# A change to a kernel

A Trainium2 kernel in raw Bass. Each change is traced through the code before it is run; then its result is given, and at the end why.

## The inputs

From the reference program:

~~~python
kernel_name = 'mk_seq_postln_d1_jaxref_r8_4c31f8'
~~~

The reference program's inputs, by name, type and shape:

~~~text
L0_attn_x: float32 [4, 512, 128]
L0_attn_Wd_q_w: float32 [128, 64]
L0_attn_Wd_q_b: float32 [64]
L0_attn_Wu_q_w: float32 [64, 128]
L0_attn_Wu_q_b: float32 [128]
L0_attn_Wq_r_w: float32 [64, 128]
L0_attn_Wq_r_b: float32 [128]
L0_attn_Wk_r_w: float32 [128, 128]
L0_attn_Wk_r_b: float32 [128]
L0_attn_Wd_kv_w: float32 [128, 64]
L0_attn_Wd_kv_b: float32 [64]
L0_attn_Wu_k_w: float32 [64, 128]
L0_attn_Wu_k_b: float32 [128]
L0_attn_Wu_v_w: float32 [64, 128]
L0_attn_Wu_v_b: float32 [128]
L0_attn_Wo_w: float32 [128, 128]
L0_attn_Wo_b: float32 [128]
L0_ffn_Wqkv: float32 [6, 128, 3072]
L0_ffn_q_scale: float32 [6, 64]
L0_ffn_k_scale: float32 [6, 64]
L0_ffn_Wo: float32 [6, 1024, 128]
L0_ffn_ln_g: float32 [6, 128]
L0_ffn_ln_b: float32 [6, 128]
L0_ffn_W1: float32 [6, 128, 682]
L0_ffn_b1: float32 [6, 682]
L0_ffn_W2: float32 [6, 341, 128]
L0_ffn_b2: float32 [6, 128]
~~~

## The kernel

This version passes the check below. Parts that the changes do not touch are left out, as marked.

~~~python
from contextlib import ExitStack
import numpy as np
import concourse.bass as bass
from concourse import mybir
F32 = mybir.dt.float32
BF16 = mybir.dt.bfloat16
ACT = mybir.ActivationFunctionType
ALU = mybir.AluOpType
AX = mybir.AxisListType
B, S, D = 4, 512, 128
NT = S // 128
H = 16
HD = D // H
LAT = 64
SCORE_SCALE = 1.0 / float(np.sqrt(np.float32(H + LAT + LAT)))
DEPTH = 6
DH = 64
HP = H // 2
W = 32
QK_SCALE = 8.0
FI = int(D * 4 * 2 / 3)
FC = [min(128, FI - c) for c in range(0, FI, 128)]
EPS = 1e-5
NIT = DEPTH * B
TERMS = 9
ROWS = TERMS * HD
class Uses:
    def __init__(self, per_turn):
        self.per_turn, self.n, self.in_loop = per_turn, 0, 0
    def enter_loop(self, turn):
        self.in_loop, self.entered = turn * self.per_turn, self.n
    def leave_loop(self, turns):
        assert self.n == self.entered + self.per_turn
        self.n, self.in_loop = self.entered + turns * self.per_turn, 0
    def now(self):
        return self.in_loop + self.n
    def next(self):
        n = self.n
        self.n += 1
        return self.in_loop + n, n
def dense_attention(nc, a, keep):
    q_parts = nc.dram_tensor("q_parts", [B, 3, HD, H, S], BF16, kind="Internal").ap()
    k_parts = nc.dram_tensor("k_parts", [B, 3, HD, H, S], BF16, kind="Internal").ap()
    m_parts = nc.dram_tensor("m_parts", [3, H * NT, 128], BF16, kind="Internal").ap()
    with ExitStack() as c:
        def sb(name, shape, dt=F32):
            return c.enter_context(nc.sbuf_tensor(name, shape, dt))
        def sem(name):
            return c.enter_context(nc.semaphore(name))
# ... lines 50 to 66 left out
        V = sb("V", [128, NT, H, 32])
# ... lines 68 to 71 left out
        P = sb("P", [128, 2, 4, NT, S])
# ... lines 73 to 80 left out
        ps_d = [c.enter_context(nc.psum_tensor(f"ps_d{i}", [128, S], F32)) for i in range(2)]
        ps_a = [c.enter_context(nc.psum_tensor(f"ps_a{i}", [128, 2, S], F32)) for i in range(2)]
        ps_pv = c.enter_context(nc.psum_tensor("ps_pv", [128, S], F32))
        ps_m = c.enter_context(nc.psum_tensor("ps_m", [128, S], F32))
# ... lines 85 to 109 left out
        G = H // 4
        ND, NA, NM = 7 + H * NT + 1, 2 + 2 * H + 2, 2 * G
        CH = 2 + 2 * G + G + 1
# ... lines 113 to 138 left out
        def group(b, g, back):
            return b + (g - back) // G, (g - back) % G
        @block.sync
        def _(sp):
            def load_x(b, dst, done):
                sp.dma_start(dst[:], a["x"][bass.ds(b, 1), :, :].rearrange("o (t p) d -> p (o t) d", p=128)).then_inc(done, 16)
            def store_parts(b, k):
                sp.wait_ge(s_part, 2 * b + k + 1)
                scr = (q_parts, k_parts)[k]
                sp.dma_start(scr[bass.ds(b, 1)].rearrange("o a d h s -> (o d h) a s"), part[:, k]).then_inc(s_scr[k], 16)
            def stack(b, g):
                h = slice(4 * g, 4 * g + 4)
                if g == 0:
                    for k in range(2):
                        sp.wait_ge(s_scr[k], 16 * (b + 1))
                if not (isinstance(b, int) and b == 0):
                    sp.wait_ge(pv_full, G * (b - 1) + g + 1)
                for pa in range(3):
                    src = q_parts[bass.ds(b, 1), pa, :, h, :].rearrange("o d h s -> o d (h s)").broadcast_to([3, HD, 4 * S])
                    sp.dma_start(Q9[24 * pa:24 * pa + 24, h, :], src).then_inc(s_stack[g], 16)
                    src = k_parts[bass.ds(b, 1), :, :, h, :].rearrange("o b d h s -> (o b d) (h s)")
                    sp.dma_start(K9[24 * pa:24 * pa + 24, h, :], src).then_inc(s_stack[g], 16)
            def negmax_rows(b, g):
                sp.wait_ge(s_nmp, G * b + g + 1)
                sp.dma_start(m_parts[:, 16 * g:16 * g + 16, :].rearrange("a r q -> r a q"), nm_part[:]).then_inc(s_nscr, 16)
                sp.wait_ge(s_nscr, 16 * (G * b + g + 1))
                sp.dma_start(Q9[ROWS:ROWS + 3, 4 * g:4 * g + 4, :],
                             m_parts[:, 16 * g:16 * g + 16, :].rearrange("a (h t) q -> a h (t q)", h=4)).then_inc(s_nrow[g], 16)
            load_x(0, x_b, s_x)
            sp.dma_start(keep.ident[:], a["ident"]).then_inc(s_ident, 16)
            for dst, src in ((wA, a["wA"]), (bcol, a["bcol"]), (wU, a["wU"])):
                sp.dma_start(dst[:], src).then_inc(s_wp, 16)
            sp.dma_start(rope[:], a["rope"]).then_inc(s_w, 16)
            sp.dma_start(wO[:], a["wO"]).then_inc(s_w, 16)
            sp.dma_start(brow[:], a["brow"].rearrange("(o r) n -> o r n", o=1).broadcast_to([128, 2, 128])).then_inc(s_w, 16)
            store_parts(0, 0)
            store_parts(0, 1)
            sp.wait_ge(s_const, 4)
            stack(0, 0)
            def body(b, old, cur, new):
                for g in range(G):
                    if g == 0 and new:
                        sp.wait_ge(s_part, 2 * (b + 1))
                        load_x(b + 1, x_b, s_x)
                    if g < G - 1 and cur:
                        stack(b, g + 1)
                    if g == 0 and old:
                        negmax_rows(b - 1, G - 1)
                    if g > 0 and cur:
                        negmax_rows(b, g - 1)
                    if g in (1, 2) and new:
                        store_parts(b + 1, g - 1)
                    if g == 2 and old:
                        sp.wait_ge(s_stats, NT * (b - 1) + 1)
                        load_x(b - 1, x_r, s_xr)
                    if g == G - 1 and new:
                        stack(b + 1, 0)
            turns(sp, body, [])
        @block.gpsimd
        def _(pool):
            nc.gpsimd.memset(V[:], 0.0).then_inc(s_const, 1)
            nc.gpsimd.memset(K9[:], 1.0).then_inc(s_const, 1)
            nc.gpsimd.memset(keep.half[:], -0.5).then_inc(s_const, 1)
            pool.wait_ge(s_const, 3)
            nc.gpsimd.memset(V[:, :, :, HD:HD + 1], 1.0).then_inc(s_const, 1)
            pool.sem_inc(s_x1, 1)
            def body(b, old, cur, new):
                if new:
                    split(pool, nc.gpsimd, b + 1, 0)
                    split(pool, nc.gpsimd, b + 1, 1)
                if cur:
                    pool.wait_ge(s_vnext, b + 1)
                    if old:
                        pool.wait_ge(pv_full, G * b)
                    pool.sem_inc(s_waited, 1)
                    nc.gpsimd.tensor_copy(V[:, :, :, 0:HD], v_next[:]).then_inc(s_v, 1)
                if old:
                    pool.wait_ge(s_var, b)
                    nc.gpsimd.tensor_tensor(rstd[:], mv[:, :, 1], keep.half[:, 0:NT], ALU.pow).then_inc(s_rstd, 1)
                    pool.wait_ge(s_y, NT * b)
                    pool.sem_inc(s_waited, 1)
                    nc.gpsimd.tensor_copy(keep.x1[:, bass.ds((b - 1) * NT, NT), :], y[:]).then_inc(s_x1, 1)
            turns(pool, body, [])
        @block.tensor
        def _(pe):
            ud, ua, um = Uses(ND), Uses(NA), Uses(NM)
            def bank_d():
                n, bank = ud.next()
                pe.wait_ge(d_free, n + 1)
                return ps_d[bank % 2]
            def bank_a():
                n, bank = ua.next()
                pe.wait_ge(a_free, n + 1)
                return ps_a[bank % 2]
            def bank_m():
                n, _ = um.next()
                pe.wait_ge(m_free, n + 1)
                return ps_m
# ... lines 237 to 243 left out
            def project_latents():
                pe.wait_ge(a_free, ua.now() + 2)
                nc.tensor.matmul(bank_a()[:, 0, :], wA[:, 0, :], xT[:], start=True, stop=True).then_inc(a_full, 1)
                return ua.now() + 2
# ... lines 248 to 252 left out
            def project_v():
                ps = bank_d()
                for t in range(NT):
                    last = nc.tensor.matmul(ps[:, 128 * t:128 * t + 128], lat[kl, 128 * t:128 * t + 128], wU[kl, 1, :],
                                            start=True, stop=True)
                last.then_inc(d_full, 1)
            def max_scores(h, tiles):
                for t in tiles:
                    nc.tensor.matmul(bank_d()[:], Q9[0:ROWS, h, 128 * t:128 * t + 128], K9[0:ROWS, h, :],
                                     start=True, stop=True).then_inc(d_full, 1)
# ... lines 263 to 319 left out
            def body(b, old, cur, new):
                for g in range(G):
                    there = (old, cur)
                    exps, values, maxima = (there[g >= back] for back in (2, 3, 1))
                    (be, ge), (bv, gv), (_, gm) = (group(b, g, back) for back in (2, 3, 1))
                    maxima_written, exps_written = ud.now() + 2, ua.now() + 2
                    if cur:
                        pe.wait_ge(s_stack[g], 96 * (b + 1))
                    if exps:
                        pe.wait_ge(s_nrow[ge], 16 * (be + 1))
                    for j in range(8):
                        i, u = j // 2, j % 2
                        if cur:
                            max_scores(4 * g + i, (2 * u, 2 * u + 1))
                        if exps:
                            exp_scores(4 * ge + i, u)
                        if j == 0 and maxima:
                            transpose_negmax(gm, maxima_written)
                        if j in values_at and values:
                            sum_values(bv, gv, values_at.index(j), exps_written)
                        if new:
                            if (g, j) == (0, 0):
                                project_x(b + 1)
                            if (g, j) == (0, 2):
                                copied = project_latents()
                            if g < 2 and j >= 5:
                                project_q_or_k(g, j - 5, copied)
                            if (g, j) == (3, 7):
                                project_v()
                        if old:
                            if (g, j) == (3, 1):
                                output_copied = transpose_output()
                            if (g, j) == (3, 3):
                                project_output(output_copied)
                    if values:
                        transpose_values(bv, gv)
                if old:
                    transpose_y(b - 1)
            turns(pe, body, [ud, ua, um])
        @block.scalar
        def _(act):
            ua = Uses(NA)
            act.preload_act_table(ACT.Exp)
            act.sem_inc(a_free, 2)
            act.sem_inc(pv_free, 1)
            def full():
                n, bank = ua.next()
                act.wait_ge(a_full, n + 1)
                return ps_a[bank % 2]
            def take_x():
                nc.scalar.copy(xT[:], full()[:, 0, :]).then_inc(a_free, 1)
            def take_latents():
                nc.scalar.activation(lat[:], full()[:, 0, :], ACT.Identity, bias=bcol[:, 0:1]).then_inc(a_free, 1)
            take_x()
            act.wait_ge(s_wp, 16 * 3)
            take_latents()
            def body(b, old, cur, new):
                for g in range(G):
                    there = (old, cur)
                    exps, values = there[g >= 2], there[g >= 3]
                    (_, ge), (bv, gv) = group(b, g, 2), group(b, g, 3)
                    for j in range(8):
                        i, u = j // 2, j % 2
                        if exps:
                            nc.scalar.activation(P[:, ge % 2, i, 2 * u:2 * u + 2, :], full()[:], ACT.Exp,
                                                 scale=SCORE_SCALE).then_inc(a_free, 1)
                        if j == values_at[-1] and values:
                            act.wait_ge(pv_full, G * bv + gv + 1)
                            nc.scalar.copy(pv_sb[:], ps_pv[:]).then_inc(pv_free, 1)
                        if new:
                            if (g, j) == (0, 0):
                                take_x()
                            if (g, j) == (0, 2):
                                take_latents()
                        if old and (g, j) == (3, 1):
                            nc.scalar.copy(oT[:], full()[:, 0, :]).then_inc(a_free, 1)
                if old:
                    nc.scalar.copy(keep.xF[:, bass.ds((b - 1) * S, S)], full()[:, 0, :]).then_inc(a_free, 1)
            turns(act, body, [ua])
# ... lines 399 to 406 left out
            def full():
                n, bank = ud.next()
                dve.wait_ge(d_full, n + 1)
                return ps_d[bank % 2]
            def full_m():
                n, _ = um.next()
                dve.wait_ge(m_full, n + 1)
                return ps_m
            def then(ins):
                n, _ = chain.next()
                ins.then_inc(s_dve, 1)
                dve.wait_ge(s_dve, n + 1)
            def rotate(b, k, n):
                bias = 1 + 3 * k
                if n < 2:
                    part_of = (t_cos, t_sin)[n]
                    nc.vector.scalar_tensor_tensor(part_of[:], full()[:], bcol[:, bias + 1 + n:bias + 2 + n], rope[:, n, :],
                                                   ALU.add, ALU.mult).then_inc(d_free, 1)
                if n == 1:
                    dve.wait_ge(d_free, ud.now() + 2)
                    then(nc.vector.tensor_tensor(t_cos[:], t_cos[:], t_sin[:], ALU.add))
                if n == 2:
                    if not (isinstance(b, int) and b == 0):
                        dve.wait_ge(s_part, 2 * (b - 1) + k + 1)
                    nc.vector.scalar_tensor_tensor(qk_f[:, k, :], full()[:], bcol[:, bias:bias + 1], t_cos[:], ALU.add, ALU.add).then_inc(d_free, 1)
                    dve.wait_ge(d_free, ud.now() + 2)
                    dve.sem_inc(s_qk, 1)
            def take_v(b):
                if not (isinstance(b, int) and b == 0):
                    dve.wait_ge(s_v, b)
                nc.vector.tensor_tensor(v_next[:], full()[:].rearrange("p (t h d) -> p t h d", t=NT, h=H),
                                        brow[:, 0:1, :].rearrange("p o (h d) -> p o h d", h=H).broadcast_to([128, NT, H, HD]),
                                        ALU.add).then_inc(d_free, 1)
                dve.wait_ge(d_free, ud.now() + 2)
                dve.sem_inc(s_vnext, 1)
            def maxima(h, tiles):
                for t in tiles:
                    nc.vector.tensor_reduce(negmax[:, h, t:t + 1], full()[:], AX.X, ALU.max, negate=True).then_inc(d_free, 1)
# ... lines 445 to 483 left out
            def body(b, old, cur, new):
                for g in range(G):
                    there = (old, cur)
                    split, values = there[g >= 1], there[g >= 3]
                    (bm, gm), (_, gv) = group(b, g, 1), group(b, g, 3)
                    for j in range(8):
                        i, u = j // 2, j % 2
                        if cur:
                            maxima(4 * g + i, (2 * u, 2 * u + 1))
                        if j == 0 and split:
                            split_negmax(bm, gm)
                        if new:
                            if g < 2 and j >= 5:
                                rotate(b + 1, g, j - 5)
                            if (g, j) == (3, 7):
                                take_v(b + 1)
                        if old:
                            if (g, j) == (3, 3):
                                sum_and_stats(b - 1)
                            if (g, j) == (3, 5):
                                normalise(b - 1)
                    if values:
                        divide(gv)
            turns(dve, body, [ud, um, chain])
def local_layers(nc, a, keep):
    with ExitStack() as c:
        def sb(name, shape, dt=F32):
            return c.enter_context(nc.sbuf_tensor(name, shape, dt))
        def sem(name):
            return c.enter_context(nc.semaphore(name))
        wqk = sb("wqk", [128, 2 * H * DH])
        wv = sb("wv", [128, 2, HP * DH])
        wo = sb("wo", [128, HP, D])
        w1 = sb("w1", [128, 2 * FI])
        w2 = sb("w2", [128, len(FC), D])
        cols = sb("cols", [128, 9])
        scales = sb("scales", [128, 4 * DH])
        tab = sb("tab", [128, NT, 4 * DH])
        mask_f = sb("mask_f", [128, 2, 2 * W])
        mask = sb("mask_bf", [128, 2, 8, 2 * W], BF16)
        ident_b = sb("ident_b", [128, 128], BF16)
        xs = sb("xs", [128, W + S])
        qk = sb("qk", [128, 2 * H, DH])
        sq = sb("sq", [128, 2 * H, DH])
        rcos = sb("rcos", [128, 2 * H, DH])
        rot = sb("rot", [128, 2 * H, DH])
        rsin = sb("rsin", [128, 2 * H, DH])
        ss = sb("ss", [128, 2 * H])
        rn = sb("rn", [128, 2 * H])
        st = sb("scaled_tab", [128, 4 * DH])
        qT = sb("qT", [128, HP, S])
        kT = sb("kT", [128, HP, W + S])
        V = sb("Vw", [128, S // W, HP, DH + 1])
        P = sb("Pl", [128, 2, 8, 2 * W])
        ss_max = sb("ss_max", [128, 8])
        PT = sb("PT", [128, 2, 4, 128])
        rden = sb("rden_l", [128, 2, 4])
        o = sb("o_l", [128, 2, 4, 2, DH])
        oT = sb("oT", [128, HP, S])
        xs2 = sb("xs2", [128, S])
        stats = sb("stats", [128, NT, 6])
        mv = sb("mv", [128, NT, 2])
        rstd = sb("rstd", [128, NT])
        xn = sb("xn", [128, NT, D])
        xnT = sb("xnT", [128, S])
        gate = sb("gate", [128, len(FC), S])
        hid = sb("hid", [128, len(FC), S])
        ps_p = [c.enter_context(nc.psum_tensor(f"ps_p{i}", [128, S], F32)) for i in range(2)]
        ps_t = [c.enter_context(nc.psum_tensor(f"ps_t{i}", [128, S], F32)) for i in range(2)]
        ps_s = c.enter_context(nc.psum_tensor("ps_s", [128, 8, 2 * W], F32))
        ps_o = c.enter_context(nc.psum_tensor("ps_o", [128, 2, S], F32))
        ps_f = c.enter_context(nc.psum_tensor("ps_f", [128, S], F32))
        s_c = sem("b_const_loaded")
        s_init = sem("b_init")
        s_initv = sem("b_init_vector")
        ld = {n: sem("ld_" + n) for n in ("wqk", "scales", "wv", "wo", "cols", "w1", "w2")}
        ready = {n: sem("ready_" + n) for n in ld}
        tab_made = sem("tab_made")
        p_full, p_free = sem("ps_p_full"), sem("ps_p_free")
        t_full, t_free = sem("ps_t_full"), sem("ps_t_free")
        f_full, f_free = sem("ps_f_full"), sem("ps_f_free")
        s_full, max_done, sub_done, exp_done = sem("scores_done"), sem("max_done"), sem("sub_done"), sem("exp_done")
        pv_done, rden_done, o_done = sem("pv_done"), sem("rden_done"), sem("o_done")
        xs_done = sem("xs_done")
        sq_done, ss_done, rm_done, rn_done = (sem(n) for n in ("sq_done", "ss_done", "rm_done", "rn_done"))
        sum_done, cos_done, sin_done, rope_done = sem("sum_done"), sem("cos_done"), sem("sin_done"), sem("rope_done")
        xs2_done = sem("xs2_done")
        values_begun, aggr_begun = sem("values_begun"), sem("aggr_begun")
        st_done, mv_done, var_done, rstd_done = sem("stats_done"), sem("mv_done"), sem("var_done"), sem("rstd_done")
        PROJ, TR, FF = 8 * NT, 16 + 8 + 8 + 1 + 3, 6
        block = c.enter_context(nc.Block())
        def turns(engine, body, counters):
            body(0, True, False)
            with engine.Fori(1, NIT - 1) as it:
                for u in counters:
                    u.enter_loop(it - 1)
                body(it, False, False)
            for u in counters:
                u.leave_loop(NIT - 2)
            body(NIT - 1, False, True)
        turn_about = ((), (0,), (1, 2), (3,))
        def ahead(it, t):
            return it + t // NT, t % NT
        @block.sync
        def _(sp):
            sp.dma_start(tab[:], a["tab"]).then_inc(s_c, 16)
            sp.dma_start(mask_f[:], a["mask"]).then_inc(s_c, 16)
            def src(n, layer):
                if n == "scales":
                    return a[n][bass.ds(layer, 1)].rearrange("o k d -> o (k d)").broadcast_to([128, 4 * DH])
                names = "o p " + " ".join("xyz"[:len(a[n].shape) - 2])
                return a[n][bass.ds(layer, 1)].rearrange(names + " -> p (o " + names[4:] + ")")
            def flat(x):
                return x[:] if len(x.shape) == 2 else x[:].rearrange("p a b -> p (a b)")
            dst = {"wqk": wqk, "scales": scales, "wv": wv, "wo": wo, "cols": cols, "w1": w1, "w2": w2}
            used = {"wqk": (p_full, PROJ * B, -4), "scales": (tab_made, NT * B, 0), "wv": (p_full, PROJ * B, 0),
                    "wo": (f_full, FF * B, 1 - FF), "cols": (f_free, FF * B, 1), "w1": (f_full, FF * B, 0), "w2": (f_full, FF * B, 0)}
            def load(layer, first):
                for group in (("wqk", "scales", "wv"), ("wo",), ("cols", "w1", "w2")):
                    for n in group:
                        if not first:
                            sem_used, per_layer, more = used[n]
                            sp.wait_ge(sem_used, layer * per_layer + more)
                        sp.dma_start(flat(dst[n]), src(n, layer)).then_inc(ld[n], 16)
                    for n in group:
                        sp.wait_ge(ld[n], 16 * (layer + 1))
                        sp.sem_inc(ready[n], B)
            load(0, True)
            with sp.Fori(1, DEPTH) as layer:
                load(layer, False)
        @block.gpsimd
        def _(pool):
            nc.gpsimd.memset(xs[:], 0.0).then_inc(s_init, 1)
            nc.gpsimd.memset(kT[:], 0.0).then_inc(s_init, 1)
            nc.gpsimd.memset(V[:], 1.0).then_inc(s_init, 1)
            pool.wait_ge(s_init, 3)
            pool.wait_ge(s_c, 32)
            def tables(it, t):
                it2, t2 = ahead(it, t)
                tiles = NT * it + t
                if t2 == 0:
                    pool.wait_ge(ready["scales"], it2 + 1)
                if not (isinstance(tiles, int) and tiles == 0):
                    pool.wait_ge(cos_done, tiles)
                    pool.wait_ge(sin_done, 2 * tiles)
                nc.gpsimd.tensor_tensor(st[:], tab[:, t2, :], scales[:], ALU.mult).then_inc(tab_made, 1)
            def sin_part(it, t):
                tiles = NT * it + t
                pool.wait_ge(p_free, 2 + 8 * tiles + 4)
                pool.wait_ge(tab_made, tiles + 1)
                if not (isinstance(tiles, int) and tiles == 0):
                    pool.wait_ge(sum_done, tiles)
                n4 = qk[:].rearrange("p (k h) (e d) -> p k h e d", k=2, e=2)
                r4 = rsin[:].rearrange("p (k h) (e d) -> p k h e d", k=2, e=2)
                sin = st[:, 2 * DH:4 * DH].rearrange("p (k o e d) -> p k o e d", k=2, o=1, e=2)
                for e in range(2):
                    nc.gpsimd.tensor_tensor(r4[:, :, :, e, :], n4[:, :, :, 1 - e, :],
                                            sin[:, :, :, e, :].broadcast_to([128, 2, H, DH // 2]), ALU.mult).then_inc(sin_done, 1)
            def inverse_norms(it, t):
                tiles = NT * it + t
                pool.wait_ge(rm_done, tiles + 1)
                nc.gpsimd.tensor_tensor(rn[:], ss[:], keep.half[:, 0:2 * H], ALU.pow).then_inc(rn_done, 1)
            def rstd_of(it):
                pool.wait_ge(var_done, it + 1)
                nc.gpsimd.tensor_tensor(rstd[:], mv[:, :, 1], keep.half[:, 0:NT], ALU.pow).then_inc(rstd_done, 1)
            nc.gpsimd.memset(xs2[:], 0.0).then_inc(s_init, 1)
            pool.wait_ge(s_init, 4)
            for t in range(2):
                tables(0, t)
                sin_part(0, t)
                inverse_norms(0, t)
            def body(it, first, last):
                for s in range(8):
                    t, hh = s // 2, s % 2
                    if hh == 0 and not (last and t + 2 >= NT):
                        tables(it, t + 2)
                        sin_part(it, t + 2)
                        inverse_norms(it, t + 2)
                    if s == 3 and not first:
                        rstd_of(it - 1)
            turns(pool, body, [])
            rstd_of(NIT - 1)
        @block.tensor
        def _(pe):
            up, ut, uf = Uses(PROJ), Uses(TR), Uses(FF)
            ident = keep.ident
            pe.wait_ge(s_init, 4)
            pe.wait_ge(s_initv, 3)
            def bank_p():
                n, bank = up.next()
                pe.wait_ge(p_free, n + 1)
                return ps_p[bank % 2]
            copied = {}
            def bank_t(what=None):
                n, bank = ut.next()
                pe.wait_ge(t_free, n + 1)
                copied[what] = n + 3
                return ps_t[bank % 2]
            def bank_f():
                n, _ = uf.next()
                pe.wait_ge(f_free, n + 1)
                return ps_f
            def project_qk(it, t, after=lambda j: None):
                it2, t2 = ahead(it, t)
                if t2 == 0:
                    pe.wait_ge(ready["wqk"], it2 + 1)
                pe.wait_ge(xs_done, 2 * (NT * it + t + 1))
                for j in range(4):
                    nc.tensor.matmul(bank_p()[:], xs[:, W + 128 * t2:W + 128 * t2 + 128], wqk[:, S * j:S * j + S],
                                     start=True, stop=True).then_inc(p_full, 1)
                    after(j)
            def project_v(it, t, windows):
                it2, t2 = ahead(it, t)
                if t2 == 0:
                    pe.wait_ge(ready["wv"], it2 + 1)
                for w in windows:
                    ps = bank_p()
                    for e in range(2):
                        last = nc.tensor.matmul(ps[64 * e:64 * e + 64, :], xs[:, 128 * t2 + W * w:128 * t2 + W * w + 2 * W],
                                                wv[:, e, :], start=True, stop=True, skip_group_check=True)
                    last.then_inc(p_full, 1)
            def transpose_qk(it, t, parts):
                pe.wait_ge(rope_done, NT * it + t + 1)
                flat = rot[:].rearrange("p h d -> p (h d)")
                for j in parts:
                    ps = bank_t()
                    for i in range(4):
                        last = nc.tensor.transpose(ps[:, 128 * i:128 * i + 128], flat[:, S * j + 128 * i:S * j + 128 * i + 128], ident[:])
                    last.then_inc(t_full, 1)
            def scores(it, s):
                t, hh = s // 2, s % 2
                n = 8 * it + s
                if not (isinstance(n, int) and n == 0):
                    pe.wait_ge(sub_done, n)
                nc.tensor.matmul(ps_s[:], ident_b[:], mask[:, 0 if t == 0 else 1, :, :], start=True, stop=False, skip_group_check=True)
                rows = slice(64 * hh, 64 * hh + 64)
                for j in range(8):
                    for w in range(4):
                        q0 = 128 * t + W * w
                        last = nc.tensor.matmul(ps_s[W * w:W * w + W, j, :], qT[rows, j, q0:q0 + W],
                                                kT[rows, j, q0:q0 + 2 * W], start=False, stop=True, skip_group_check=True)
                last.then_inc(s_full, 1)
            def transpose_p(n, bank):
                pe.wait_ge(exp_done, n + 1)
                ps = bank_t("PT")
                for j in range(4):
                    last = nc.tensor.transpose(ps[:, 128 * j:128 * j + 128], P[:, bank, 2 * j:2 * j + 2, :].rearrange("p e k -> p (e k)"), ident[:])
                last.then_inc(t_full, 1)
            def values(it, s):
                t, hh = s // 2, s % 2
                n = 8 * it + s
                pe.wait_ge(t_free, copied["PT"])
                pe.wait_ge(p_free, 2 + 8 * (NT * it + t + 1))
                if not (isinstance(n, int) and n == 0):
                    pe.wait_ge(o_done, n)
                pe.sem_inc(values_begun, 1)
                for j in range(4):
                    for e in range(2):
                        for w in range(4):
                            rows = slice(64 * e, 64 * e + 64)
                            last = nc.tensor.matmul(ps_o[W * w:W * w + W, e, (DH + 1) * j:(DH + 1) * (j + 1)],
                                                    PT[rows, s % 2, j, W * w:W * w + W], V[rows, 4 * t + w, 4 * hh + j, :],
                                                    start=True, stop=True, skip_group_check=True)
                last.then_inc(pv_done, 1)
            def transpose_o(n, bank):
                pe.wait_ge(o_done, n + 1)
                ps = bank_t("oT")
                for j in range(4):
                    last = nc.tensor.transpose(ps[:, 128 * j:128 * j + 128], o[:, bank, j, :, :].rearrange("p e d -> p (e d)"), ident[:])
                last.then_inc(t_full, 1)
            def output_projection(it):
                ps = bank_f()
                pe.wait_ge(ready["wo"], it + 1)
                pe.wait_ge(t_free, copied["oT"])
                for j in range(HP):
                    last = nc.tensor.matmul(ps[:], wo[:, j, :], oT[:, j, :], start=j == 0, stop=j == HP - 1)
                last.then_inc(f_full, 1)
            def ffn_in(it):
                ps = bank_f()
                pe.wait_ge(xs2_done, 2 * (it + 1))
                for t in range(NT):
                    last = nc.tensor.transpose(ps[:, 128 * t:128 * t + 128], xs2[:, 128 * t:128 * t + 128], ident[:])
                last.then_inc(f_full, 1)
            def ffn_norm(it):
                ps = bank_t("xnT")
                pe.wait_ge(f_free, FF * it + 3)
                for t in range(NT):
                    last = nc.tensor.transpose(ps[:, 128 * t:128 * t + 128], xn[:, t, :], ident[:])
                last.then_inc(t_full, 1)
            def ffn_gates(it, chunks):
                pe.wait_ge(t_free, copied["xnT"])
                pe.wait_ge(ready["w1"], it + 1)
                for k in chunks:
                    m, c0 = FC[k], FI + 128 * k
                    nc.tensor.matmul(bank_t(f"gate{k}")[0:m, :], w1[:, c0:c0 + m], xnT[:], start=True, stop=True).then_inc(t_full, 1)
            def ffn_values(it, k):
                c0, m = 128 * k, FC[k]
                pe.wait_ge(t_free, copied[f"gate{k}"])
                nc.tensor.matmul(bank_f()[0:m, :], w1[:, c0:c0 + m], xnT[:], start=True, stop=True).then_inc(f_full, 1)
            def ffn_out(it):
                ps = bank_f()
                pe.wait_ge(ready["w2"], it + 1)
                for k, m in enumerate(FC):
                    last = nc.tensor.matmul(ps[:], w2[0:m, k, :], hid[0:m, k, :], start=k == 0, stop=k == len(FC) - 1)
                last.then_inc(f_full, 1)
            project_qk(0, 0)
            project_v(0, 0, (0, 1, 2, 3))
            transpose_qk(0, 0, range(4))
            project_qk(0, 1)
            project_v(0, 1, (0, 1, 2, 3))
            def body(it, first, last):
                for s in range(8):
                    t, hh = s // 2, s % 2
                    n = 8 * it + s
                    proj = not (last and t + 2 >= NT)
                    scores(it, s)
                    if not (first and s == 0):
                        transpose_p(n - 1, (s - 1) % 2)
                    if not first and s == 6:
                        ffn_gates(it - 1, (2,))
                    if hh == 0 and not (last and t + 1 >= NT):
                        if proj:
                            project_qk(it, t + 2, lambda j: transpose_qk(it, t + 1, turn_about[j]))
                        else:
                            transpose_qk(it, t + 1, range(4))
                    if not first and s == 3:
                        ffn_in(it - 1)
                    if proj and hh == 1:
                        project_v(it, t + 2, (0, 1))
                    if not first and s in (6, 7):
                        ffn_values(it - 1, 0 if s == 6 else 2)
                    if proj and hh == 1:
                        project_v(it, t + 2, (2, 3))
                    if not first:
                        if s == 4:
                            ffn_norm(it - 1)
                    if not (first and s < 2):
                        transpose_o(n - 2, s % 2)
                    if not (first and s == 0):
                        values(it if s else it - 1, (s - 1) % 8)
                    if not first:
                        if s == 1:
                            output_projection(it - 1)
                        if s == 5:
                            ffn_gates(it - 1, (0, 1))
                        if s == 6:
                            ffn_values(it - 1, 1)
                    if not first and s == 7:
                        ffn_out(it - 1)
            turns(pe, body, [up, ut, uf])
            it, n = NIT - 1, 8 * NIT
            transpose_p(n - 1, 1)
            values(it, 7)
            transpose_o(n - 2, 0)
            transpose_o(n - 1, 1)
            output_projection(it)
            ffn_in(it)
            ffn_norm(it)
            ffn_gates(it, (0, 1, 2))
            for k in range(3):
                ffn_values(it, k)
            ffn_out(it)
        @block.scalar
        def _(act):
            up, ut = Uses(PROJ), Uses(TR)
            act.preload_act_table(ACT.Exp)
            act.sem_inc(p_free, 2)
            act.sem_inc(t_free, 2)
            def full_p():
                n, bank = up.next()
                act.wait_ge(p_full, n + 1)
                return ps_p[bank % 2]
            def full_t():
                n, bank = ut.next()
                act.wait_ge(t_full, n + 1)
                return ps_t[bank % 2]
            x = keep.xF
            def shift(it, t):
                it2, t2 = ahead(it, t)
                base = (it2 % B) * S + 128 * t2
                tiles = NT * it + t
                if not (isinstance(tiles, int) and tiles < NT):
                    act.wait_ge(p_full, 8 * (tiles - 3))
                nc.scalar.copy(xs[0:64, W + 128 * t2:W + 128 * t2 + 128], x[0:64, bass.ds(base, 128)]).then_inc(xs_done, 1)
                skip = 1 if t2 == 0 else 0
                nc.scalar.copy(xs[64:128, W + 128 * t2 + skip:W + 128 * t2 + 128],
                               x[64:128, bass.ds(base - 1 + skip, 128 - skip)]).then_inc(xs_done, 1)
            def shift2(it):
                act.wait_ge(f_free, FF * it + 2)
                base = (it % B) * S
                nc.scalar.copy(xs2[0:64, :], x[0:64, bass.ds(base, S)]).then_inc(xs2_done, 1)
                nc.scalar.copy(xs2[64:128, 1:S], x[64:128, bass.ds(base, S - 1)]).then_inc(xs2_done, 1)
            def take_qk(it, t, after=lambda j: None):
                tiles = NT * it + t
                if not (isinstance(tiles, int) and tiles == 0):
                    act.wait_ge(cos_done, tiles)
                    act.wait_ge(sin_done, 2 * tiles)
                for j in range(4):
                    nc.scalar.copy(qk[:, 8 * j:8 * j + 8, :], full_p()[:].rearrange("p (h d) -> p h d", d=DH)).then_inc(p_free, 1)
                    after(j)
                act.wait_ge(p_free, 2 + 8 * tiles + 4)
                nc.scalar.activation(sq[:], qk[:], ACT.Square).then_inc(sq_done, 1)
            def take_v(it, t, windows):
                _, t2 = ahead(it, t)
                for w in windows:
                    nc.scalar.copy(V[:, 4 * t2 + w, :, 0:DH], full_p()[:].rearrange("p (h d) -> p h d", d=DH)).then_inc(p_free, 1)
            def take_qkT(it, t, parts):
                _, t2 = ahead(it, t)
                for j in parts:
                    src = full_t()[:].rearrange("p (j q) -> p j q", j=4)
                    dst, c0 = (qT, 0) if j < 2 else (kT, W)
                    nc.scalar.copy(dst[:, 4 * (j % 2):4 * (j % 2) + 4, c0 + 128 * t2:c0 + 128 * t2 + 128], src).then_inc(t_free, 1)
            def exps(n, bank):
                act.wait_ge(sub_done, n + 1)
                nc.scalar.activation(P[:, bank], P[:, bank], ACT.Exp, scale=QK_SCALE).then_inc(exp_done, 1)
            def take_PT(n, bank):
                ps = full_t()
                if not (isinstance(n, int) and n < 2):
                    act.wait_ge(pv_done, n - 1)
                nc.scalar.copy(PT[:, bank], ps[:].rearrange("p (j q) -> p j q", j=4)).then_inc(t_free, 1)
            def take_oT(s):
                t, hh = s // 2, s % 2
                nc.scalar.copy(oT[:, 4 * hh:4 * hh + 4, 128 * t:128 * t + 128],
                               full_t()[:].rearrange("p (j q) -> p j q", j=4)).then_inc(t_free, 1)
            def take_xnT(it):
                ps = full_t()
                act.wait_ge(ready["cols"], it + 1)
                nc.scalar.activation(xnT[:], ps[:], ACT.Identity, bias=cols[:, 1:2], scale=cols[:, 0:1]).then_inc(t_free, 1)
            def gates(it, chunks):
                for k in chunks:
                    m = FC[k]
                    nc.scalar.activation(gate[0:m, k, :], full_t()[0:m, :], ACT.Gelu, bias=cols[0:m, 6 + k:7 + k]).then_inc(t_free, 1)
            act.wait_ge(s_init, 4)
            for t in range(3):
                shift(0, t)
            take_qk(0, 0)
            take_v(0, 0, (0, 1, 2, 3))
            take_qkT(0, 0, range(4))
            take_qk(0, 1)
            take_v(0, 1, (0, 1, 2, 3))
            def body(it, first, last):
                for s in range(8):
                    t, hh = s // 2, s % 2
                    n = 8 * it + s
                    proj = not (last and t + 2 >= NT)
                    if not (first and s == 0):
                        take_PT(n - 1, (s - 1) % 2)
                    if not first and s == 6:
                        gates(it - 1, (2,))
                    if hh == 0 and not (last and t + 1 >= NT):
                        if proj:
                            take_qk(it, t + 2, lambda j: take_qkT(it, t + 1, turn_about[j]))
                        else:
                            take_qkT(it, t + 1, range(4))
                    if proj and hh == 1:
                        take_v(it, t + 2, (0, 1))
                    if proj and hh == 1:
                        take_v(it, t + 2, (2, 3))
                    if hh == 1 and not (first and s == 1):
                        take_oT((s - 2) % 8)
                    exps(n, s % 2)
                    if not first and s == 2:
                        shift2(it - 1)
                    if not first:
                        if s == 4:
                            take_xnT(it - 1)
                    if hh == 1 and not (last and t + 3 >= NT):
                        shift(it, t + 3)
                    if hh == 0 and not (first and s == 0):
                        take_oT((s - 2) % 8)
                    if not first and s == 5:
                        gates(it - 1, (0, 1))
            turns(act, body, [up, ut])
            take_PT(8 * NIT - 1, 1)
            take_oT(6)
            take_oT(7)
            shift2(NIT - 1)
            take_xnT(NIT - 1)
            gates(NIT - 1, (0, 1, 2))
        @block.vector
        def _(dve):
            uf = Uses(FF)
            dve.sem_inc(f_free, 1)
            dve.wait_ge(s_c, 32)
            nc.vector.tensor_copy(ident_b[:], keep.ident[:]).then_inc(s_initv, 1)
            for k in range(2):
                nc.vector.tensor_copy(mask[:, k], mask_f[:, k:k + 1, :].broadcast_to([128, 8, 2 * W])).then_inc(s_initv, 1)
            x = keep.xF
            def full_f():
                n, _ = uf.next()
                dve.wait_ge(f_full, n + 1)
                return ps_f
            def maxima(it, s):
                n = 8 * it + s
                dve.wait_ge(s_full, n + 1)
                nc.vector.tensor_reduce(ss_max[:], ps_s[:], AX.X, ALU.max).then_inc(max_done, 1)
                dve.wait_ge(max_done, n + 1)
                nc.vector.tensor_tensor(P[:, s % 2], ps_s[:], ss_max[:].rearrange("p (h o) -> p h o", o=1).broadcast_to([128, 8, 2 * W]),
                                        ALU.subtract).then_inc(sub_done, 1)
            def norms(it, t):
                tiles = NT * it + t
                dve.wait_ge(sq_done, tiles + 1)
                nc.vector.tensor_reduce(ss[:], sq[:], AX.X, ALU.add).then_inc(ss_done, 1)
                dve.wait_ge(ss_done, tiles + 1)
                nc.vector.tensor_scalar(ss[:], ss[:], 1e-24, None, ALU.max).then_inc(rm_done, 1)
            def times_cos(it, t):
                tiles = NT * it + t
                dve.wait_ge(tab_made, tiles + 1)
                if not (isinstance(tiles, int) and tiles == 0):
                    dve.wait_ge(rope_done, tiles)
                nc.vector.tensor_tensor(rcos[:].rearrange("p (k h) d -> p k h d", k=2), qk[:].rearrange("p (k h) d -> p k h d", k=2),
                                        st[:, 0:2 * DH].rearrange("p (k o d) -> p k o d", k=2, o=1).broadcast_to([128, 2, H, DH]),
                                        ALU.mult).then_inc(cos_done, 1)
            def rotate(it, t):
                tiles = NT * it + t
                dve.wait_ge(sin_done, 2 * (tiles + 1))
                dve.wait_ge(cos_done, tiles + 1)
                nc.vector.tensor_tensor(rcos[:], rcos[:], rsin[:], ALU.add).then_inc(sum_done, 1)
                dve.wait_ge(sum_done, tiles + 1)
                dve.wait_ge(rn_done, tiles + 1)
                nc.vector.tensor_tensor(rot[:], rcos[:], rn[:].rearrange("p (h o) -> p h o", o=1).broadcast_to([128, 2 * H, DH]),
                                        ALU.mult).then_inc(rope_done, 1)
            def divide(n, bank):
                dve.wait_ge(pv_done, n + 1)
                v = ps_o[:, :, 0:4 * (DH + 1)].rearrange("p e (j d) -> p e j d", j=4)
                nc.vector.reciprocal(rden[:], v[:, :, :, DH]).then_inc(rden_done, 1)
                dve.wait_ge(rden_done, n + 1)
                nc.vector.tensor_tensor(o[:, bank].rearrange("p j e d -> p e j d"), v[:, :, :, 0:DH],
                                        rden[:].rearrange("p e (j o) -> p e j o", o=1).broadcast_to([128, 2, 4, DH]),
                                        ALU.mult).then_inc(o_done, 1)
            def residual(it):
                ps = full_f()
                cur = x[:, bass.ds((it % B) * S, S)]
                nc.vector.tensor_tensor(cur, ps[:], cur, ALU.add).then_inc(f_free, 1)
            def norm_stats(it):
                ps = full_f()
                for t in range(NT):
                    nc.vector.bn_stats(stats[:, t, :], ps[:, 128 * t:128 * t + 128]).then_inc(st_done, 1)
                dve.wait_ge(st_done, NT * (it + 1))
                dve.sem_inc(aggr_begun, 1)
                for t in range(NT):
                    nc.vector.bn_aggr(mv[:, t, :], stats[:, t, :]).then_inc(mv_done, 1)
                dve.wait_ge(mv_done, NT * (it + 1))
                nc.vector.tensor_scalar(mv[:, :, 1], mv[:, :, 1], EPS, None, ALU.add).then_inc(var_done, 1)
            def norm(it):
                dve.wait_ge(rstd_done, it + 1)
                for t in range(NT):
                    last = nc.vector.tensor_scalar(xn[:, t, :], ps_f[:, 128 * t:128 * t + 128], mv[:, t, 0:1], rstd[:, t:t + 1],
                                                   ALU.subtract, ALU.mult)
                last.then_inc(f_free, 1)
            def hidden(it, k):
                m = FC[k]
                ps = full_f()
                nc.vector.scalar_tensor_tensor(hid[0:m, k, :], ps[0:m, :], cols[0:m, 3 + k:4 + k], gate[0:m, k, :],
                                               ALU.add, ALU.mult).then_inc(f_free, 1)
            def ffn_residual(it):
                ps = full_f()
                cur = x[:, bass.ds((it % B) * S, S)]
                nc.vector.scalar_tensor_tensor(cur, ps[:], cols[:, 2:3], cur, ALU.add, ALU.add).then_inc(f_free, 1)
            for t in range(2):
                norms(0, t)
                times_cos(0, t)
                rotate(0, t)
            def body(it, first, last):
                for s in range(8):
                    t, hh = s // 2, s % 2
                    n = 8 * it + s
                    proj = not (last and t + 2 >= NT)
                    maxima(it, s)
                    if not first and s == 2:
                        residual(it - 1)
                    if not first and s == 4:
                        norm(it - 1)
                    if not first and s in (6, 7):
                        hidden(it - 1, 0 if s == 6 else 2)
                    if proj and hh == 0:
                        norms(it, t + 2)
                    if proj and hh == 1:
                        times_cos(it, t + 2)
                        rotate(it, t + 2)
                    if not (first and s == 0):
                        divide(n - 1, (s - 1) % 2)
                    if not first and s == 6:
                        hidden(it - 1, 1)
                    if not first and s == 3:
                        norm_stats(it - 1)
                    if not first and s == 7:
                        ffn_residual(it - 1)
            turns(dve, body, [uf])
            it = NIT - 1
            divide(8 * NIT - 1, 1)
            residual(it)
            norm_stats(it)
            norm(it)
            for k in range(3):
                hidden(it, k)
            ffn_residual(it)
def final_layernorm(nc, a, keep, out):
    with ExitStack() as c:
        y = c.enter_context(nc.sbuf_tensor("y_fin", [128, B * NT, D], F32))
        stats = c.enter_context(nc.sbuf_tensor("stats_c", [128, B * NT, 6], F32))
        mv = c.enter_context(nc.sbuf_tensor("mv_c", [128, B * NT, 2], F32))
        rstd = c.enter_context(nc.sbuf_tensor("rstd_c", [128, B * NT], F32))
        ps = [c.enter_context(nc.psum_tensor(f"ps_c{b}", [128, NT, D], F32)) for b in range(B)]
        s_t, s_y, s_st, s_mv, s_var, s_rstd, s_n, s_out = (c.enter_context(nc.semaphore(n)) for n in (
            "c_transposed", "c_summed", "c_stats", "c_mv", "c_var", "c_rstd", "c_normed", "c_stored"))
        block = c.enter_context(nc.Block())
        @block.tensor
        def _(pe):
            for b in range(B):
                for t in range(NT):
                    last = nc.tensor.transpose(ps[b][:, t, :], keep.xF[:, b * S + 128 * t:b * S + 128 * t + 128], keep.ident[:])
                last.then_inc(s_t, 1)
        @block.gpsimd
        def _(pool):
            for b in range(B):
                pool.wait_ge(s_var, b + 1)
                nc.gpsimd.tensor_tensor(rstd[:, NT * b:NT * b + NT], mv[:, NT * b:NT * b + NT, 1], keep.half[:, 0:NT],
                                        ALU.pow).then_inc(s_rstd, 1)
        @block.vector
        def _(dve):
            for b in range(B):
                tiles = slice(NT * b, NT * b + NT)
                dve.wait_ge(s_t, b + 1)
                nc.vector.tensor_tensor(y[:, tiles, :], ps[b][:], keep.x1[:, tiles, :], ALU.add).then_inc(s_y, 1)
                dve.wait_ge(s_y, b + 1)
                for t in range(NT * b, NT * b + NT):
                    nc.vector.bn_stats(stats[:, t, :], y[:, t, :]).then_inc(s_st, 1)
                dve.wait_ge(s_st, NT * (b + 1))
                for t in range(NT * b, NT * b + NT):
                    nc.vector.bn_aggr(mv[:, t, :], stats[:, t, :]).then_inc(s_mv, 1)
                dve.wait_ge(s_mv, NT * (b + 1))
                nc.vector.tensor_scalar(mv[:, tiles, 1], mv[:, tiles, 1], EPS, None, ALU.add).then_inc(s_var, 1)
                dve.wait_ge(s_rstd, b + 1)
                for t in range(NT * b, NT * b + NT):
                    nc.vector.tensor_scalar(y[:, t, :], y[:, t, :], mv[:, t, 0:1], rstd[:, t:t + 1],
                                            ALU.subtract, ALU.mult).then_inc(s_n, 1)
        @block.sync
        def _(sp):
            for b in range(B):
                sp.wait_ge(s_n, NT * (b + 1))
                sp.dma_start(out[b].rearrange("(t p) d -> p t d", p=128), y[:, NT * b:NT * b + NT, :]).then_inc(s_out, 16)
            sp.wait_ge(s_out, 16 * B)
class Kept:
    pass
def program(nc, a, out):
    with ExitStack() as c:
        keep = Kept()
        keep.ident = c.enter_context(nc.sbuf_tensor("ident", [128, 128], F32))
        keep.half = c.enter_context(nc.sbuf_tensor("minus_half", [128, 128], F32))
        keep.x1 = c.enter_context(nc.sbuf_tensor("x1", [128, B * NT, 128], F32))
        keep.xF = c.enter_context(nc.sbuf_tensor("xF", [128, B * S], F32))
        dense_attention(nc, a, keep)
        local_layers(nc, a, keep)
        final_layernorm(nc, a, keep, out)
def shape_constants():
    f = np.float32
    pos = np.arange(S, dtype=f)[:, None]
    ids = np.arange(D // 2, dtype=f)
    theta = (f(10000.0) ** (f(-2.0) * ids)).astype(f) / f(D // 2)
    r = (pos * theta[None, :]).astype(f)
    feat = dense_order()
    cos, sin = np.cos(r).T[feat // 2], np.sin(r).T[feat // 2]
    sin = np.where((feat % 2 == 0)[:, None], -sin, sin)
    rope_a = np.stack([cos, sin], 1).astype(f)
    half = np.arange(0, DH, 2, dtype=f)
    inv_freq = (f(1.0) / f(10000.0) ** (half / f(DH))).astype(f)
    t = np.arange(S, dtype=f)
    freqs = (t[:, None] * inv_freq[None, :]).astype(f)
    freqs = np.concatenate([freqs, freqs], -1)
    base = ((half + f(0.4 * DH)) / f(1.4 * DH)).astype(f)
    scale = (base[None, :] ** ((t - f(S // 2)) / f(W // 2))[:, None]).astype(f)
# ... lines 1156 to 1164 left out
    other = np.tile(mask, (4, 1))
# ... lines 1166 to 1169 left out
def dense_order():
    return np.arange(D).reshape(H, HD).T.reshape(-1)
def lay_out(v):
    v = {k: np.asarray(x) for k, x in v.items()}
    A, F = (lambda n: v["L0_attn_" + n]), (lambda n: v["L0_ffn_" + n])
# ... lines 1175 to 1204 left out
def kernel(**inputs):
# ... lines 1206 to 1209 left out
    aps = {n: nc.dram_tensor("in_" + n, x.shape, mybir.dt.from_np(x.dtype), kind="ExternalInput").ap() for n, x in arrays.items()}
    out = nc.dram_tensor("y_out", (B, S, D), F32, kind="ExternalOutput").ap()
# ... lines 1212 to 1215 left out
~~~

## The check

Each version is built for the chip and then run in the instruction-level simulator with its race detector on. The run must end, and the outputs must be finite and agree with the reference within bounds. A version can fail by a data race, a semaphore race, a deadlock, NaN or inf, wrong values, a read of memory that it has not written, or a refusal by the build. The simulator fills memory that was never written with NaN and refuses most reads of bytes that still belong to an earlier tile.

## Change 1, to the kernel above

~~~diff
--- before.py
+++ after.py
@@ -614,8 +614,8 @@
         @block.gpsimd
         def _(pool):
             nc.gpsimd.memset(xs[:], 0.0).then_inc(s_init, 1)
-            nc.gpsimd.memset(kT[:], 0.0).then_inc(s_init, 1)
-            nc.gpsimd.memset(V[:], 1.0).then_inc(s_init, 1)
+            nc.gpsimd.memset(kT[:, :, 0:W], 0.0).then_inc(s_init, 1)
+            nc.gpsimd.memset(V[:, :, :, DH:DH + 1], 1.0).then_inc(s_init, 1)
             pool.wait_ge(s_init, 3)
             pool.wait_ge(s_c, 32)
             def tables(it, t):
@@ -788,9 +788,10 @@
                 last.then_inc(f_full, 1)
             project_qk(0, 0)
             project_v(0, 0, (0, 1, 2, 3))
-            transpose_qk(0, 0, range(4))
             project_qk(0, 1)
             project_v(0, 1, (0, 1, 2, 3))
+            transpose_qk(0, 0, range(4))
+            pe.wait_ge(t_free, 2 + 4)
             def body(it, first, last):
                 for s in range(8):
                     t, hh = s // 2, s % 2
@@ -918,9 +919,9 @@
                 shift(0, t)
             take_qk(0, 0)
             take_v(0, 0, (0, 1, 2, 3))
-            take_qkT(0, 0, range(4))
             take_qk(0, 1)
             take_v(0, 1, (0, 1, 2, 3))
+            take_qkT(0, 0, range(4))
             def body(it, first, last):
                 for s in range(8):
                     t, hh = s // 2, s % 2
@@ -1043,6 +1044,8 @@
             for t in range(2):
                 norms(0, t)
                 times_cos(0, t)
+                if t == 1:
+                    dve.wait_ge(t_full, 4)
                 rotate(0, t)
             def body(it, first, last):
                 for s in range(8):
~~~

### Trace

1. Hunks.
 - Pool memsets: kT shrinks to columns 0:W (0–31), V to column DH (64). `s_init` still gets one increment each.
 - PE prologue: `transpose_qk(0, 0, range(4))` moves behind `project_v(0, 1)`, and `pe.wait_ge(t_free, 2 + 4)` is added. This touches rot, ps_t, t_full, t_free.
 - ACT prologue: `take_qkT(0, 0, range(4))` moves behind `take_v(0, 1)`. This touches qT, kT.
 - DVE prologue: `dve.wait_ge(t_full, 4)` before `rotate(0, 1)`. This touches rot.

2. Is any kT byte read before it is written? `scores` reads `kT[rows, j, q0:q0 + 2 * W]` with q0 = 128t + 32w. For t=0 that spans columns 0–159: 0–31 from the memset, 32–159 from `take_qkT(0, 0)` parts 2 and 3 (c0 = W, all eight j, 128 partitions). For t=1 it spans 128–287, and tile 1 writes 160–287. For t=3 the end is 96+384+64 = 544 = W+S, written by tile 3 at 416–543. In later turns all columns hold data. Every column has a writer.

3. V: `values` reads `V[rows, 4 * t + w, 4 * hh + j, :]`, 65 columns. Columns 0–63 come from `take_v`, which copies windows 0–3 of each tile on all 128 partitions; both e halves of ps_p are written by the two matmuls. `values` has `pe.wait_ge(p_free, 2 + 8 * (NT * it + t + 1))`, at tile 0 the value 10, after all eight copies. Column 64 is memset, never overwritten (`0:DH`), and PE waits `s_init` 4. Both memset slices are strided views on Pool in SBUF; the printed dense part uses the same form on its V. The count to 4 remains xs, kT, V, xs2.

4. Do the counters still agree? PE uses ps_p 0–15 and then ps_t 0–3; ACT takes ps_p 0–15 and then ps_t 0–3. Each Uses object ends the prologue at 16 and 4 as before, so bank parity and `copied` are unaltered.

5. Does the new order hang? PE transposes wait `rope_done` 1. `rotate(0, 0)` comes before the new DVE wait and needs sin_done 2, cos_done 1, rn_done 1, all from tile 0. `project_qk(0, 1)` needs p_free up to 12, from ACT's copies; ACT's `take_qk(0, 1)` waits cos_done 1 and sin_done 2. `project_v(0, 1)` ends at p_free 16 and ACT goes on to 18. Transposes 0 and 1 find t_free 2; numbers 2 and 3 wait 3 and 4, supplied by `take_qkT`. Then t_full is 4, t_free 6. DVE's wait at 4 opens, and `rotate(0, 1)` gives rope_done 2. Nothing before that needs rope_done 2. The chain is acyclic.

6. Was rot guarded by the old order? ACT's Square of tile 1 formerly followed `take_qkT(0, 0)`, so rn_done 2 implied the transposes had ended. That is lost now: Square precedes the takes. `dve.wait_ge(t_full, 4)` replaces it; only PE increments t_full, in order, on the last transpose of each part, and the Trainium skill says matmuls complete in program order. The write of rot stands behind that wait.

7. Do scores(0, 0) see qT and kT finished? Formerly p_free for late projections followed the takes on ACT. Now `t_free` 6 needs ACT's initial 2 plus all four copies, so it is complete. Tile 1's takes write kT 160–287 while scores 0 and 1 read below 160: disjoint. scores(0, 2) follows `transpose_p(0)`, at s=1, which waits exp_done 1, after those takes on ACT.

8. Other buffers near the move: qk is overwritten for tile 1 after cos_done 1 and sin_done 2; sq after DVE's reduce, which cos_done 1 follows. ss is rewritten by norms(0, 1) after `rotate(0, 0)` awaited rn_done 1. st waits cos_done and sin_done. For tile 2, `rotate(0, 2)` awaits rn_done 3, whose Square follows the take of part 3 of tile 1. These lines are untouched. `turns` of this block is printed and enters the loop at it=1.

9. Weighing: no fault found. The riskiest access is the write of rot by `rotate(0, 1)` against PE's transposes of tile 0, closed by `dve.wait_ge(t_full, 4)`; next is scores(0, 0) on qT/kT, closed by `pe.wait_ge(t_free, 2 + 4)`. The forecast is a pass.

Verdict before the run: it passes the check (chance of passing: 92 in 100).

### Result

The version passed the check.

## Why change 1 passed

A near version failed with a data race:

~~~text
RaceCondition: Single-core race (core 0)
WRITE(kT) without proper synchronization with prior op READ(kT) which is PE instruction #998, but this WRITE is only synchronized with PE instructions through #992.
Prior Instruction I-3570 :  PE Matmult out=[dt.float32@ps_s_set:[[512, 32], [1, 64]]] in=[dt.float32@kT_set:[[4352, 64], [1, 64]], dt.float32@qT_set:[[4096, 64], [1, 32]]] start_tensor_calc=False stop_tensor_calc=True tile_size=(64, 32) tile_position=(0, 0) 
Current Instruction I-6443 : ACT TensorCopy wait:S[ps_t_full]>=3 out=[dt.float32@kT_set+32:[[4352, 128], [544, 4], [1, 128]]] in=[dt.float32@ps_t0_set:[[512, 128], [1, 512]]]  update:S[ps_t_free]++1
~~~

From that version to this one:

~~~diff
--- before.py
+++ after.py
@@ -792,4 +792,5 @@
             project_v(0, 1, (0, 1, 2, 3))
             transpose_qk(0, 0, range(4))
+            pe.wait_ge(t_free, 2 + 4)
             def body(it, first, last):
                 for s in range(8):
@@ -1044,4 +1045,6 @@
                 norms(0, t)
                 times_cos(0, t)
+                if t == 1:
+                    dve.wait_ge(t_full, 4)
                 rotate(0, t)
             def body(it, first, last):
~~~

The riskiest place is `scores(0, 0)`. After the move, ACT's `take_qkT(0, 0, range(4))` comes behind `take_v(0, 1, ...)`, so no `p_free` value PE waits for shows that qT and kT are written. `scores(0, 0)` skips its `sub_done` wait at n = 0. What holds it is `pe.wait_ge(t_free, 2 + 4)`: ACT's initial 2 plus the four copies.

The near version lacks that line. Its message shows an ACT TensorCopy, waiting `ps_t_full>=3`, that writes kT from offset 32. This is part j = 2 of tile 0. Its earlier partner is a PE Matmult reading kT and qT into `ps_s`, and the copy is ordered with PE only through #992, short of #998. PE had issued the score matmuls without waiting for the two copies into kT: its bank wait for the fourth transpose part, `t_free` 4, covers only the two copies into qT. The code gives the rule: a read in `scores` needs a wait that opens only after the copies, here the one on their own increment.

In the kernel before the change, the copies preceded `take_qk(0, 1)` on ACT, so the `p_free` waits of `project_v(0, 1)` covered them.

`dve.wait_ge(t_full, 4)` guards rot against `rotate(0, 1)` in the same way. The message does not name rot, and no run of a version lacking only this line is shown.

On a chip. No chip run of this version is shown, and a pass in the simulator leaves that open.

The trace in hindsight. The forecast was right. Step 7 decided it: `t_free` 6 stands for the initial 2 and four copies, and the near version's message shows the kT race that appears without the wait. Step 6 gives the sound reason for the DVE wait on rot; the near run does not test it alone. Recounted: kT columns 0–159 for tile 0 and up to 544 for tile 3, `p_free` 10 for the values of tile 0, 12 and 16 for the projections of tile 1, `s_init` 4. Step 5's chain holds, and the pass settles its question of a hang, as well as the narrower memsets of steps 2 and 3.

To carry over. When copies on one engine are moved behind later copies of a prologue, list each wait that covered them only through the old order, and check that the consumer now has a wait that opens only after the moved copies, such as one on their own semaphore count; do the same for the buffer that the moved transposes read.
